# Graph attention with residual, normalisation and quantised feed-forward over grouped graphs

A Trainium2 kernel in raw Bass, and a series of changes to it. Each change is traced through the code, then its result is given.

The kernel works through NG groups of four graphs, with group data double-buffered by half and the stages of neighbouring groups overlapped. A preparation phase transposes and multiplies the weights, then `steps` runs the pipelined body, and each compute engine's `finish` drains the last groups as t = NG - 1, t1 = NG and t2 = NG + 1. The tensor engine makes scores, attention outputs and feed-forward products in PSUM, and the banks `ring_w[n]` serve the y, o and z results in turn. The scalar engine does exponentials, casts and normalisation, the vector engine does masks, sums, low-order parts and quantisation, and GPSIMD does products, norm coefficients and bias adds. Every engine has its own instruction stream, and counting semaphores awaited at values derived from the step order them.

## The inputs

The reference program's inputs, by name, type and shape:

~~~text
x: float32 [64, 128, 384]
adj: int32 [64, 128, 128]
L0_gnn_W1: float32 [384, 384]
L0_gnn_b1: float32 [384]
L0_gnn_W2: float32 [384, 384]
L0_gnn_b2: float32 [384]
L0_gnn_W3: float32 [384, 384]
L0_gnn_b3: float32 [384]
L0_gnn_W4: float32 [384, 384]
L0_gnn_b4: float32 [384]
L0_ffn_weight_t: int8 [384, 384]
L0_ffn_bias: float32 [384]
~~~

## The kernel

This version passes the check below. Parts that the changes do not touch are left out, as marked.

~~~python
from contextlib import ExitStack
import concourse.bass as bass
from concourse import mybir
ALU = mybir.AluOpType
ACT = mybir.ActivationFunctionType
AX = mybir.AxisListType
F32 = mybir.dt.float32
F16 = mybir.dt.float16
BF16 = mybir.dt.bfloat16
I32 = mybir.dt.int32
U32 = mybir.dt.uint32
EPS = 1e-5
SCALE = 28.0
NEG = -1e9
KEEP = 3e38
ACT_SCALE = 0.02
EFF_SCALE = ACT_SCALE * 0.01
MAGIC = 1.5 * 2.0**23
XS = 16.0
PS = 4096.0
DIA, NOSELF, PRIOR = range(3)
BY_Y, BY_A, BY_V = range(3)
TINY = 1e-20
# ... lines 24 to 35 left out
def build(nc, x, adj, W1, b1, W2, b2, W3, b3, W4, b4, Wq, bias, out):
    B, P, D = x.shape
    G = 4
    NG = B // G
    C = D // P
    Y2 = D + 1
    assert P == 128 and D % P == 0 and B % (2 * G) == 0 and D < 512
    with ExitStack() as ctx:
        def sb(name, shape, dt=F32):
            return ctx.enter_context(nc.sbuf_tensor(name, shape, dt))
        def sem(name):
            return ctx.enter_context(nc.semaphore(name))
        def sems(name, n):
            return [sem(f"{name}{i}") for i in range(n)]
        ps = ctx.enter_context(nc.psum_tensor("ps", [P, 8, 512], F32))
# ... lines 51 to 146 left out
        nm2 = sb("nm2", [P, G])
        xq = sb("xq", [P, G, D], BF16)
        xqt = sb("xqt", [P, G, C, P], BF16)
        flat_w = w_in[:].rearrange("p n c d -> p (n c d)")
        o_t = flat_w[:, 0:2 * G * D].rearrange("p (s g d) -> p s g d", s=2, g=G)
        v2 = flat_w[:, 2 * G * D:3 * G * D].rearrange("p (g d) -> p g d", g=G)
        w_loaded = sems("w_loaded", 4)
        b9_loaded = sem("b9_loaded")
        b_loaded = sem("b_loaded")
        wq_loaded = sem("wq_loaded")
        ident_zero = sem("ident_zero")
        ident_ready = sem("ident_ready")
        ident_cast = sem("ident_cast")
# ... lines 160 to 245 left out
        def last(eng):
            return [Step(eng, NG + k, True) for k in (-1, 0, 1)]
        def slot_count(t, half, ahead):
            odd = (half + ahead) % 2
            if t.peeled:
                return 16 * ((t.value + ahead - odd) // 2 + 1)
            return (t.value + (ahead - odd + 2)) * 8
        block = ctx.enter_context(nc.Block())
        @block.sync
        def _(sp):
            def load(t, half, ahead):
                g, slot = t.value + ahead, (half + ahead) % 2
                sp.dma_start(x_t[:, slot], x_dram[g] if isinstance(g, int) else
                             x_dram[bass.ds(g, 1)].rearrange("k n g d -> (k n) g d")
                             ).then_inc(x_loaded[slot], 16)
                sp.dma_start(adj_t[:, slot], adj_dram[g] if isinstance(g, int) else
                             adj_dram[bass.ds(g, 1)].rearrange("k n g m -> (k n) g m")
                             ).then_inc(adj_loaded[slot], 16)
            first = Step(sp, 0, True)
            for n, w in ((3, W4), (2, W3), (1, W2), (0, W1)):
                sp.dma_start(w_in[:, n, :, 0:D], w.rearrange("(c p) d -> p c d", p=P)
                             ).then_inc(w_loaded[n], 16)
            load(first, 0, 0)
            load(first, 0, 1)
            sp.dma_start(wq_in[:], Wq.rearrange("(c p) m -> p c m", p=P)).then_inc(wq_loaded, 16)
            def step(t, half, b, c):
                if not (t.peeled and t.value + 2 >= NG):
                    sp.wait_ge(xb_done, t + 1)
                    sp.wait_ge(keep_done, t + 1)
                    sp.wait_ge(masked_done, t + 1)
                    load(t, half, 2)
                if c:
                    g = t.value - 2
                    for i in range(G):
                        sp.wait_ge(out_done[i], t - 1)
                    dst = out_dram[g] if isinstance(g, int) else \
                        out_dram[bass.ds(g, 1)].rearrange("k n g d -> (k n) g d")
                    sp.dma_start(dst, o_t[:, half]).then_inc(stored[half], 16)
            def finish():
                for g in (NG - 3, NG - 2):
                    for i in range(G):
                        sp.wait_ge(out_done[i], g + 1)
                    sp.dma_start(out_dram[g], o_t[:, g % 2]).then_inc(stored[g % 2], 16)
                for i in range(G):
                    sp.wait_ge(out_done[i], NG)
                    sp.dma_start(out_dram[NG - 1, :, i], o_t[:, 1, i]).then_inc(stored[1], 16)
                sp.wait_ge(stored[0], 16 * (NG // 2))
                sp.wait_ge(stored[1], 16 * (NG // 2 + G - 1))
            steps(sp, step)
            finish()
        @block.tensor
        def _(pe):
            def prep():
                bank = [0]
                def take():
                    i = bank[0]
                    if i >= 8:
                        pe.wait_ge(prep_sb, i - 7)
                    bank[0] += 1
                    return ps[:, i % 8, :]
                def summed(acc, width, stationary, moving):
                    for k in range(C):
                        mm = pe.matmul(acc[:, 0:width], stationary(k), moving(k),
                                       start=(k == 0), stop=(k == C - 1))
                    mm.then_inc(prep_pe, 1)
                pe.wait_ge(ident_ready, 1)
                for n in (3, 2):
                    pe.wait_ge(w_loaded[n], 16)
                    for i in range(C):
                        acc = take()
                        for k in range(C):
                            mm = pe.transpose(acc[:, P * k:P * (k + 1)],
                                              w_in[:, n, k, P * i:P * (i + 1)], ident[:])
                        mm.then_inc(prep_pe, 1)
                pe.wait_ge(b9_loaded, 16 * 3)
                pe.transpose(take()[:, 0:3 * C], b9[:], ident[0:3 * C, 0:3 * C]).then_inc(prep_pe, 1)
                pe.wait_ge(prep_sb, C)
                for i in range(C):
                    summed(take(), D, lambda k: w_in[:, 2, k, P * i:P * (i + 1)], lambda k: w4t[:, k, :])
                pe.wait_ge(w_loaded[0], 16)
                pe.wait_ge(w_loaded[1], 16)
                pe.wait_ge(prep_sb, 2 * C + 1)
                for i in range(C):
                    summed(take(), D + 1, lambda k: w_in[:, 0, k, P * i:P * (i + 1)],
                           lambda k: w_in[:, 1, k, :])
                pe.wait_ge(bwide_ready, 2)
                summed(take(), D + 1, lambda k: bwide[:, 0, k, :], lambda k: w_in[:, 1, k, :])
                pe.wait_ge(prep_sb, 2 + 3 * C)
                transposes_x(Step(pe, -1, True), False)
                summed(take(), D, lambda k: bwide[:, 1, k, :], lambda k: w4t[:, k, :])
                pe.wait_ge(prep_sb, 3 + 4 * C)
                pe.wait_ge(yw_ready, 1)
                pe.wait_ge(ident_cast, 1)
            def product(acc, pairs, opens=True, closes=True):
                for n, (st, mv) in enumerate(pairs):
                    mm = pe.matmul(acc, st, mv, start=(opens and n == 0), stop=(closes and n == len(pairs) - 1))
                return mm
            def transpose_x(chunk):
                for i in range(G):
                    mm = pe.transpose(xt_bank[chunk][:, P * i:P * (i + 1)],
                                      xn[:, i, P * chunk:P * (chunk + 1)], ident[:])
                mm.then_inc(xt_ps[chunk], 1)
            def y_unit(half, n):
                i, second = divmod(n, 2)
# ... lines 350 to 357 left out
            def q_unit(half, j):
# ... lines 359 to 363 left out
                product(q_bank[j], pairs).then_inc(q_ps[j], 1)
            def z_unit(i):
                product(ring_w[i][:, 0:D], [(xqt[:, i, k, :], wq[:, k, :]) for k in range(C)]
                        ).then_inc(z_ps[i], 1)
# ... lines 368 to 378 left out
            def transposes_x(t, b):
                pe.wait_ge(xn_done, t + 2)
                pe.wait_ge(ft_done, t + 0)
                transpose_x(0)
                pe.wait_ge(q_lo_done[1], t + 1)
                transpose_x(1)
                if b:
                    pe.wait_ge(gt_lo_done, t + 0)
                else:
                    pe.wait_ge(q_lo_done[0], t + 1)
                transpose_x(2)
# ... lines 390 to 395 left out
            def p_t(t, late=0):
                pe.wait_ge(pn_done, t + 0)
                for i in range(G):
                    mm = pe.transpose(pt_bank[late][:, P * i:P * (i + 1)], pn[:, i, :], ident[:])
                mm.then_inc(pt_ps, 1)
            def f_t(t, late=0):
                pe.wait_ge(f_lo_done, t + 0)
                for h in range(2):
                    for i in range(G):
                        mm = pe.transpose(ft_bank[late][:, P * (G * h + i):P * (G * h + i + 1)],
                                          f_hl[:, h, i, :], ident16[:])
                mm.then_inc(ft_ps, 1)
            def pf_t(t, late=0):
                pe.wait_ge(pt_lo_done, t + 0)
                for i in range(G):
                    rows = slice(P * i, P * (i + 1))
                    mm = product(gt_bank[late][:, rows], [
                        (f_hl[:, 0, i, :], pt_hi[:, rows]), (f_hl[:, 0, i, :], pt_lo[:, rows]),
                        (f_hl[:, 1, i, :], pt_hi[:, rows])])
                mm.then_inc(gt_ps, 1)
# ... lines 416 to 451 left out
            def z_units(t, units):
                for n in units:
                    pe.wait_ge(xqt_done[n // 2], t - 1)
                    pe.wait_ge(y_lo_done[4 + n], t + 1)
                    z_unit(n)
            def o_units(t, half, c):
                pe.wait_ge(ft_done, t + 0)
                pe.wait_ge(gt_lo_done, t + 0)
                pe.wait_ge(y_lo_done[2 * G - 1], t + 0)
                for n in range(G):
                    if c:
                        pe.wait_ge(out_done[n], t - 1)
                    else:
                        pe.wait_ge(y_lo_done[4 + n], t + 1)
                    o_unit(half, n)
            def step(t, half, b, c):
# ... lines 468 to 472 left out
                if b:
                    pe.wait_ge(scores_read, t + 0)
                    p_t(t)
                    if c:
                        pe.wait_ge(xqt_done[0], t - 1)
                    f_t(t)
                pe.wait_ge(xqt_done[1], t - 1)
                q_unit(half, 1)
                if b:
                    pe.wait_ge(q_lo_done[0], t + 1)
                    pf_t(t)
                pe.wait_ge(pt_lo_done, t + 0)
                q_unit(half, 2)
                transposes_x(t, b)
# ... lines 487 to 489 left out
            def finish():
                t, t1, t2 = last(pe)
                ys_and_q0(t, 1, True, True)
                pe.wait_ge(xqt_done[1], t - 1)
                q_unit(1, 1)
                pe.wait_ge(scores_read, t + 0)
                q_unit(1, 2)
                pe.wait_ge(xqt_done[0], t - 1)
                p_t(t, 1)
                pe.wait_ge(q_lo_done[0], t + 1)
                f_t(t, 1)
                scores(t, 1)
                pe.wait_ge(q_lo_done[1], t + 1)
                pf_t(t, 1)
                z_units(t, range(G))
                o_units(t, 1, True)
                pe.wait_ge(pt_lo_done, t1 - 1)
                p_t(t1, 1)
                pe.wait_ge(ft_done, t1 - 1)
                f_t(t1, 1)
                pe.wait_ge(gt_lo_done, t1 - 1)
                pf_t(t1, 1)
                pe.wait_ge(ft_done, t1 + 0)
                for n in range(G):
                    pe.wait_ge(x1_done[n], t1 - 1)
                    product(ring_w[n][:, 0:D], o_pairs(0, n)[0], closes=False)
                pe.wait_ge(gt_lo_done, t1 + 0)
                for n in range(G):
                    product(ring_w[n][:, 0:D], o_pairs(0, n)[1], opens=False).then_inc(o_ps[n], 1)
                pe.wait_ge(xq_done, t1 - 1)
                quantised_t(0)
                quantised_t(1)
                for n in range(G):
                    pe.wait_ge(xqt_done[n // 2], t1 - 1)
                    pe.wait_ge(x1_done[n], t1 + 0)
                    z_unit(n)
                for h in range(2):
                    pe.wait_ge(xq_done, t2 - 1 + h)
                    quantised_t(h)
                    for n in (2 * h, 2 * h + 1):
                        pe.wait_ge(xqt_done[h], t2 - 1)
                        pe.wait_ge(out_done[n], t2 - 2)
                        z_unit(n)
            prep()
# ... lines 534 to 536 left out
        def _(act):
# ... lines 538 to 543 left out
            def prep():
                n = [0]
                def copy(dst, last=True):
                    acc = ps[:, n[0] % 8, 0:dst.shape[-1]]
                    act.wait_ge(prep_pe, n[0] + 1)
                    n[0] += 1
                    nc.scalar.activation(dst, acc, ACT.Copy).then_inc(prep_sb, 1)
                for i in range(C):
                    copy(w4t[:, i])
                for i in range(C):
                    copy(y32[:, i, 0:D])
                act.wait_ge(w_loaded[1], 16)
                act.wait_ge(prep_pe, 2 * C + 1)
                nc.scalar.activation(w_in[:, 1, :, D], ps[:, 2 * C, C:2 * C], ACT.Copy)
                copy(bcol[:].rearrange("p n c -> p (n c)"))
                for i in range(C):
                    copy(y32[:, i, D:2 * D])
                act.wait_ge(y_scale_ready, 1)
                for i in range(C):
                    nc.scalar.activation(yw_hi[:, i, 0:2 * D], y32[:, i], ACT.Copy,
                                         scale=w_scale[:, BY_Y:BY_Y + 1]).then_inc(yw_hi_ready, 1)
                for i in range(C):
                    copy(a32[:, i])
                copy(c32[:])
                xt_high(Step(act, -1, True), 1)
                copy(b3w4[:])
                act.wait_ge(scales_ready, 1)
                nc.scalar.activation(a_hi[:], a32[:, :, 0:D], ACT.Copy,
                                     scale=w_scale[:, BY_A:BY_A + 1]).then_inc(a_hi_ready, 1)
                act.wait_ge(wq_loaded, 16)
                nc.scalar.activation(
                    wq[:].rearrange("p c d -> p (c d)"),
                    wq_in[:].rearrange("p c d -> p (c d)").bitcast(mybir.dt.int8), ACT.Copy
                    ).then_inc(wq_ready, 1)
            def bounds(t, half):
                act.wait_ge(keep_done, t + 1)
                act.wait_ge(scores_read, t + 0)
                nc.scalar.activation(bound[:, 0], keep0[:, half], ACT.Identity, bias=neg_s[:], scale=KEEP)
                nc.scalar.activation(bound[:, 1], keep1[:], ACT.Identity, bias=neg_s[:],
                                     scale=KEEP).then_inc(bound_done, 1)
            def y_high(t, half, n):
                i, second = divmod(n, 2)
                lo, hi = (D, D + Y2) if second else (0, D)
                act.wait_ge(y_ps[n], t + 1)
                nc.scalar.activation(y_hi[:, half, i, lo:hi], ring_w[n % 4][:, 0:hi - lo],
                                     ACT.Copy).then_inc(y_hi_done[n], 1)
            def exps(t, kind):
                for i in range(G):
                    ins = nc.scalar.activation(ex[:, kind, i], masked[:, kind, i], ACT.Exp,
                                               bias=ebias[:, kind, i:i + 1], scale=k_att[:],
                                               accum_out=esum[:, kind, i:i + 1])
                ins.then_inc(ex_done[kind], 1)
            def exps_att(t, kind):
                act.wait_ge(ebias_done, t + 0)
                act.wait_ge((u_done, None, pn_done)[kind and 2], t - 1)
                act.wait_ge((rsum2_done, None, rsum_done)[kind and 2], t - 1)
                exps(t, kind)
            def xt_high(t, half):
                act.wait_ge(s_ps, t + 0)
                for k in range(C):
                    act.wait_ge(xt_ps[k], t + 2)
                    nc.scalar.activation(xt_hi[:, 1 - half, k, :], xt_bank[k], ACT.Copy
                                         ).then_inc(xt_hi_done[k], 1)
# ... lines 607 to 612 left out
            def exp_fused(t):
                act.wait_ge(u_done, t + 0)
                act.wait_ge(rr_done, t + 0)
                act.wait_ge(f2_done, t - 1)
                for i in range(G):
                    ins = nc.scalar.activation(fexp[:, i], u[:, i], ACT.Exp, scale=rr[:, i:i + 1])
                ins.then_inc(fexp_done, 1)
            def exp_prior(t):
                act.wait_ge(pbias_done, t + 1)
                act.wait_ge(u_done, t + 0)
                act.wait_ge(rsum2_done, t + 0)
                exps(t, PRIOR)
            def norm50(half, graphs):
                for i in graphs:
                    ins = nc.scalar.activation(v2[:, i], x1[:, half, i], ACT.Identity,
                                               bias=nm2[:, i:i + 1], scale=rs2[:, i:i + 1])
                ins.then_inc(v2_done, 1)
            def quantised_sb(t):
                act.wait_ge(z_ps[G - 1], t - 2)
                for h in range(2):
                    act.wait_ge(xqt_ps[h], t - 1)
                    nc.scalar.activation(
                        xqt[:, 2 * h:2 * h + 2].rearrange("p g c m -> p (g c m)"),
                        u_bank[h][:, 0:2 * D], ACT.Copy).then_inc(xqt_done[h], 1)
            def f_high(t):
                act.wait_ge(fn_done, t + 0)
                act.wait_ge(gt_ps, t - 1)
                act.wait_ge(ft_ps, t - 1)
                nc.scalar.activation(f_hl[:, 0], fn[:], ACT.Copy, scale=PS).then_inc(f_hi_done, 1)
            def p_t_high(t, late=0):
                act.wait_ge(pt_ps, t + 0)
                nc.scalar.activation(pt_hi[:], pt_bank[late], ACT.Copy, scale=PS).then_inc(pt_hi_done, 1)
            def f_t_sb(t, late=0):
                act.wait_ge(ft_ps, t + 0)
                act.wait_ge(o_ps[G - 1], t - 1)
                nc.scalar.activation(ft_hl[:].rearrange("p h g m -> p (h g m)"),
                                     ft_bank[late], ACT.Copy).then_inc(ft_done, 1)
            def pf_t_high(t, late=0):
                act.wait_ge(gt_ps, t + 0)
                nc.scalar.activation(gt_hi[:], gt_bank[late], ACT.Copy, scale=1.0 / PS
                                     ).then_inc(gt_hi_done, 1)
            def to_q0(t, half, b, c):
                act.wait_ge(o_ps[G - 1], t - 1)
                y_high(t, half, 0)
                if c:
                    act.wait_ge(nm2_done, t - 1)
                    act.wait_ge(xq_done, t - 2)
                    norm50(half, range(G))
                y_high(t, half, 1)
# ... lines 662 to 690 left out
            def finish():
                t, t1, t2 = last(act)
                to_q0(t, 1, True, True)
                q_high(t, 1)
                q_high(t, 2)
                p_t_high(t, 1)
                f_t_sb(t, 1)
                exp_prior(t)
                pf_t_high(t, 1)
                exps_att(t1, DIA)
                exps_att(t1, NOSELF)
                exp_fused(t1)
                p_t_high(t1, 1)
                f_high(t1)
                f_t_sb(t1, 1)
                pf_t_high(t1, 1)
                act.wait_ge(nm2_done, t1 - 1)
                act.wait_ge(xq_done, t1 - 2)
                norm50(0, range(G))
                quantised_sb(t1)
                act.wait_ge(xq_done, t2 - 2)
                for h in range(2):
                    act.wait_ge(nm2_done, t2 - 1 + h)
                    norm50(1, (2 * h, 2 * h + 1))
                quantised_sb(t2)
# ... lines 716 to 719 left out
        def _(dve):
            chained = [0]
            def chain(ins):
                chained[0] += 1
                ins.then_inc(prep_chain, 1)
                dve.wait_ge(prep_chain, chained[0])
            def stats1(t, half, ahead, i):
# ... lines 727 to 730 left out
                if i == G - 1:
                    ins.then_inc(st1_done, 1)
            def means1(t, ahead):
                dve.wait_ge(ident_ready, 1)
                dve.wait_ge(st1_done, t + (ahead + 1))
                for i in range(G):
                    ins = nc.vector.bn_aggr(mv1[:, i], st1[:, i])
                ins.then_inc(mv1_done, 1)
            def keeps(t, half):
                dve.wait_ge(adj_loaded[half], slot_count(t, half, 0))
                dve.wait_ge(bound_done, t + 0)
                nc.vector.tensor_scalar(keep0[:, half], adj_t[:, half], 0.0, None, ALU.not_equal)
                nc.vector.tensor_scalar(keep1[:], adj_t[:, half], 1.0, None, ALU.not_equal
                                        ).then_inc(keep_done, 1)
            def prep():
                chain(nc.vector.memset(mhalf[:], -0.5))
                dve.wait_ge(ident_ready, 1)
                nc.vector.tensor_copy(ident16[:], ident[:])
                nc.vector.tensor_copy(identb[:], ident[:]).then_inc(ident_cast, 1)
                def greatest(n, src):
                    return nc.vector.tensor_reduce(wmax[:, n:n + 1], src, AX.X, ALU.max,
                                                   apply_absolute_value=True)
                for i in range(C):
                    dve.wait_ge(prep_sb, C + 1 + i)
                    greatest(i, y32[:, i, 0:D])
                dve.wait_ge(prep_sb, 2 * C + 1)
                for n, src in enumerate((0, 2)):
                    nc.vector.tensor_copy(bwide[:, n], bcol[:, src].rearrange("p (c o) -> p c o", o=1)
# ... lines 759 to 763 left out
                for i in range(C):
                    dve.wait_ge(prep_sb, 2 + 2 * C + i)
                    ins = greatest(C + i, y32[:, i, D:2 * D])
                ins.then_inc(y_max_ready, 1)
                def scales(lo, hi):
                    chain(nc.vector.tensor_scalar(top[:, lo:hi], top[:, lo:hi], TINY, None, ALU.max))
# ... lines 770 to 776 left out
                for i in range(C):
                    dve.wait_ge(yw_hi_ready, i + 1)
                    ins = nc.vector.scalar_tensor_tensor(
                        yw_lo[:, i, 0:2 * D], y32[:, i], w_scale[:, BY_Y:BY_Y + 1], yw_hi[:, i, 0:2 * D],
                        ALU.mult, ALU.subtract)
                ins.then_inc(yw_ready, 1)
                for i in range(C):
                    dve.wait_ge(prep_sb, 2 + 3 * C + i)
                    greatest(2 * C + i, a32[:, i, 0:D])
                greatest(3 * C + 1, a32[:, :, D])
                dve.wait_ge(prep_sb, 2 + 4 * C)
                greatest(3 * C, c32[:, 0:D]).then_inc(a_max_ready, 1)
                xt_low(Step(dve, -1, True), 1)
                dve.wait_ge(a_max_shared, 1)
                nc.vector.tensor_copy(top[:, BY_V:BY_V + 1], wmax_all[:, 3 * C + 1:3 * C + 2])
                chain(nc.vector.tensor_reduce(top[:, BY_A:BY_A + 1], wmax_all[:, 2 * C:3 * C + 1], AX.X,
                                              ALU.max))
                chain(scales(BY_A, BY_V + 1))
                pow_a, rpow_a = pow2[:, BY_A:BY_A + 1], rpow2[:, BY_A:BY_A + 1]
# ... lines 796 to 812 left out
                nc.vector.tensor_scalar(c_s[:], c_col[:], scale_a, XS, ALU.mult, ALU.mult
                                        ).then_inc(scales_ready, 1)
                dve.wait_ge(prep_sb, 3 + 4 * C)
                dve.wait_ge(b_loaded, 16 * 3)
                chain(nc.vector.tensor_tensor(b34[:], b3w4[:], brow[:, 0, :], ALU.add))
                nc.vector.tensor_tensor(b34[:], b34[:], brow[:, 1, :], ALU.add).then_inc(b34_ready, 1)
                dve.wait_ge(a_hi_ready, 1)
                nc.vector.scalar_tensor_tensor(a_lo[:], a32[:, :, 0:D], scale_a, a_hi[:],
                                               ALU.mult, ALU.subtract).then_inc(a_ready, 1)
                dve.wait_ge(scales_ready, 1)
            def y_low(t, half, n):
                i, second = divmod(n, 2)
                lo, hi = (D, D + Y2) if second else (0, D)
                dve.wait_ge(y_hi_done[n], t + 1)
                nc.vector.tensor_tensor(y_lo[:, half, i, lo:hi], ring_w[n % 4][:, 0:hi - lo],
                                        y_hi[:, half, i, lo:hi], ALU.subtract).then_inc(y_lo_done[n], 1)
            def final(t, half, n):
                dve.wait_ge(z_ps[n], t - 1)
                nc.vector.scalar_tensor_tensor(o_t[:, half, n], ring_w[n][:, 0:D], EFF_SCALE,
                                               o_t[:, half, n], ALU.mult, ALU.add).then_inc(out_done[n], 1)
            def x1_rows(t, half, n):
                dve.wait_ge(o_ps[n], t + 0)
                nc.vector.scalar_tensor_tensor(x1[:, 1 - half, n], ring_w[n][:, 0:D], k_out[:],
                                               xb[:, 1 - half, n], ALU.mult, ALU.add).then_inc(x1_done[n], 1)
            def row_stats(t, prev, n, closes=False):
                dve.wait_ge(x1_done[n], t + 0)
                ins = nc.vector.bn_stats(st2[:, n], x1[:, prev, n])
                if closes:
                    ins.then_inc(st2_done, 1)
            def q_low(t, j):
                dve.wait_ge(q_hi_done[j], t + 1)
                nc.vector.scalar_tensor_tensor(q_lo[:, j, :], q_bank[j], c_s[:, j:j + 1],
                                               q_hi[:, j, :], ALU.add, ALU.subtract).then_inc(q_lo_done[j], 1)
            def xt_low(t, half):
                for k in range(C):
                    dve.wait_ge(xt_hi_done[k], t + 2)
                    nc.vector.tensor_tensor(xt_lo[:, 1 - half, k, :], xt_bank[k],
                                            xt_hi[:, 1 - half, k, :], ALU.subtract
                                            ).then_inc(xt_lo_done[k], 1)
            def masked_scores(t, prev):
                dve.wait_ge(s_ps, t + 0)
                dve.wait_ge(ex_done[DIA], t - 1)
                dve.wait_ge(ex_done[NOSELF], t - 1)
                sc = s_bank.rearrange("p (g m) -> p g m", g=G)
                nc.vector.tensor_tensor(masked[:, DIA], sc, bound[:, 0], ALU.min)
                nc.vector.tensor_tensor(masked[:, NOSELF], sc, bound[:, 1], ALU.min
                                        ).then_inc(scores_read, 1)
                nc.vector.tensor_tensor(rsum_hl[:], y_hi[:, prev, :, 2 * D], y_lo[:, prev, :, 2 * D],
                                        ALU.add).then_inc(rhl_done, 1)
                dve.wait_ge(scores_read, t + 0)
                nc.vector.tensor_reduce(mx[:], masked[:, DIA:NOSELF + 1], AX.X, ALU.max).then_inc(mx_done, 1)
                dve.wait_ge(rhl_done, t + 0)
                nc.vector.tensor_scalar(r2[:], rsum_hl[:].rearrange("p (o g) -> p o g", o=1)
                                        .to_broadcast([P, 2, G]), r_k[:], beta_s[:], ALU.mult, ALU.add
                                        ).then_inc(r2_done, 1)
                dve.wait_ge(r2_done, t + 0)
                dve.wait_ge(mx_done, t + 0)
                nc.vector.tensor_tensor(attmax[:], mx[:], r2[:], ALU.add).then_inc(attmax_done, 1)
                dve.wait_ge(attmax_done, t + 0)
                nc.vector.tensor_tensor(rdiff[:], r2[:], attmax[:], ALU.subtract).then_inc(rdiff_done, 1)
                dve.wait_ge(rdiff_done, t + 0)
                nc.vector.tensor_scalar(ebias[:, DIA:NOSELF + 1], rdiff[:], k_att[:], None, ALU.mult
                                        ).then_inc(ebias_done, 1)
            def prior(t, half):
                dve.wait_ge(bound_done, t + 1)
                dve.wait_ge(ex_done[PRIOR], t + 0)
                nc.vector.scalar_tensor_tensor(masked[:, PRIOR], adj_t[:, half], six_s[:], bound[:, 0],
                                               ALU.mult, ALU.min).then_inc(masked_done, 1)
                dve.wait_ge(masked_done, t + 1)
                nc.vector.tensor_reduce(mx_prior[:], masked[:, PRIOR], AX.X, ALU.max
                                        ).then_inc(mx_prior_done, 1)
                dve.wait_ge(mx_prior_done, t + 1)
                nc.vector.tensor_scalar(allm[:], mx_prior[:], neg_s[:], None, ALU.is_le)
                nc.vector.tensor_scalar(ebias[:, PRIOR], mx_prior[:], k_neg[:], None, ALU.mult
                                        ).then_inc(pbias_done, 1)
            def clip(graphs):
                lo, hi = graphs
                nc.vector.tensor_scalar(v2[:, lo:hi], v2[:, lo:hi], 127.0, -128.0, ALU.min, ALU.max
                                        ).then_inc(vc_done, 1)
            def quantise(graphs):
                lo, hi = graphs
                nc.vector.tensor_scalar(xq[:, lo:hi], v2[:, lo:hi], MAGIC, -MAGIC, ALU.add, ALU.add
                                        ).then_inc(xq_done, 1)
            def sums_dia_prior(t):
                dve.wait_ge(ex_done[DIA], t + 0)
                dve.wait_ge(ex_done[PRIOR], t + 0)
                dve.wait_ge(fexp_done, t - 1)
                nc.vector.reciprocal(rsum[:, DIA], esum[:, DIA])
                nc.vector.reciprocal(rsum[:, PRIOR], esum[:, PRIOR]).then_inc(rsum2_done, 1)
            def sums_product(t):
                dve.wait_ge(rsum2_done, t + 0)
                nc.vector.tensor_tensor(rr[:], rsum[:, DIA], rsum[:, PRIOR], ALU.mult).then_inc(rr_done, 1)
            def sums_noself(t):
                dve.wait_ge(ex_done[NOSELF], t + 0)
                dve.wait_ge(pn_done, t - 1)
                nc.vector.reciprocal(rsum[:, NOSELF], esum[:, NOSELF]).then_inc(rsum_done, 1)
            def fusion(t, prev):
                dve.wait_ge(fexp_done, t + 0)
                dve.wait_ge(fn_done, t - 1)
                for i in range(G):
                    ins = nc.vector.scalar_tensor_tensor(f2[:, i], keep0[:, prev, i], allm[:, i:i + 1],
                                                         fexp[:, i], ALU.max, ALU.mult,
                                                         accum_out=fsum[:, i:i + 1])
                ins.then_inc(f2_done, 1)
                dve.wait_ge(f2_done, t + 0)
                nc.vector.reciprocal(rf[:], fsum[:]).then_inc(rf_done, 1)
            def f_low(t):
                dve.wait_ge(f_hi_done, t + 0)
                nc.vector.scalar_tensor_tensor(f_hl[:, 1], fn[:], PS, f_hl[:, 0], ALU.mult,
                                               ALU.subtract).then_inc(f_lo_done, 1)
            def p_t_low(t, late=0):
                dve.wait_ge(pt_hi_done, t + 0)
                nc.vector.scalar_tensor_tensor(pt_lo[:], pt_bank[late], PS, pt_hi[:], ALU.mult,
                                               ALU.subtract).then_inc(pt_lo_done, 1)
            def pf_t_low(t, late=0):
                dve.wait_ge(gt_hi_done, t + 0)
                nc.vector.scalar_tensor_tensor(gt_lo[:], gt_bank[late], 1.0 / PS, gt_hi[:], ALU.mult,
                                               ALU.subtract).then_inc(gt_lo_done, 1)
            def means2(count, graphs):
                dve.wait_ge(ident_ready, 1)
                dve.wait_ge(st2_done, count)
                for i in graphs:
                    ins = nc.vector.bn_aggr(mv2[:, i], st2[:, i])
                ins.then_inc(mv2_done, 1)
# ... lines 937 to 977 left out
            def step(t, half, b, c):
                prev = 1 - half
                to_q0(t, half, b, c, True)
                if c:
                    dve.wait_ge(x1b_done, t - 1)
                    final(t, half, 0)
                    final(t, half, 1)
# ... lines 985 to 1005 left out
                    row_stats(t, prev, 2)
                    row_stats(t, prev, 3, True)
                    means2(t + 0, range(G))
            def finish():
                t, t1, t2 = last(dve)
                to_q0(t, 1, True, True, False)
                q_low(t, 1)
                prior(t, 1)
                q_low(t, 2)
                p_t_low(t, 1)
                dve.wait_ge(x1b_done, t - 1)
                masked_scores(t1, 1)
                pf_t_low(t, 1)
                for n in range(G):
                    final(t, 1, n)
                sums_dia_prior(t1)
                sums_product(t1)
                dve.wait_ge(xb_done, t + 0)
                dve.wait_ge(ve2_done, t - 1)
                dve.wait_ge(mr2_done, t - 1)
                x1_rows(t, 1, 0)
                x1_rows(t, 1, 1)
                sums_noself(t1)
                x1_rows(t, 1, 2)
                fusion(t1, 1)
                x1_rows(t, 1, 3)
                row_stats(t, 0, 0)
                p_t_low(t1, 1)
                row_stats(t, 0, 1)
                f_low(t1)
                row_stats(t, 0, 2)
                row_stats(t, 0, 3, True)
                means2(t + 0, range(G))
                pf_t_low(t1, 1)
                dve.wait_ge(xb_done, t1 + 0)
                dve.wait_ge(ve2_done, t1 - 1)
                dve.wait_ge(mr2_done, t1 - 1)
                x1_rows(t1, 0, 0)
                dve.wait_ge(v2_done, t1 - 1)
                clip((0, G))
                x1_rows(t1, 0, 1)
                row_stats(t1, 1, 0)
                row_stats(t1, 1, 1, True)
                dve.wait_ge(vc_done, t1 - 1)
                dve.wait_ge(xqt_ps[1], t1 - 2)
                quantise((0, G))
                means2(t1 + 0, (0, 1))
                x1_rows(t1, 0, 2)
                x1_rows(t1, 0, 3)
                row_stats(t1, 1, 2)
                row_stats(t1, 1, 3, True)
                means2(t1 + 1, (2, 3))
                dve.wait_ge(x1b_done, t1 - 1)
                final(t1, 0, 0)
                final(t1, 0, 1)
                for h in range(2):
                    dve.wait_ge(v2_done, t2 - 1 + h)
                    clip((2 * h, 2 * h + 2))
                    dve.wait_ge(vc_done, t2 - 1 + h)
                    dve.wait_ge(xqt_ps[1], t2 - 2)
                    quantise((2 * h, 2 * h + 2))
                    if h == 0:
                        final(t1, 0, 2)
                        final(t1, 0, 3)
                for n in range(G):
                    dve.wait_ge(x1b_done, t2 - 1 + n // 2)
                    final(t2, 1, n)
            prep()
            steps(dve, step)
            finish()
        @block.gpsimd
        def _(pool):
            nc.gpsimd.memset(ident[:], 0.0).then_inc(ident_zero, 1)
            pool.wait_ge(ident_zero, 1)
            nc.gpsimd.affine_select(out=ident[:], in_=ident[:], compare_op=ALU.not_equal, fill=1.0, base=0,
                                    pattern=[[-1, P]], channel_multiplier=1).then_inc(ident_ready, 1)
            def norm_coefficients(mv, ve, rs, mr, nm, mv_done, ve_done, rs_done, mr_done, nm_done, scale,
                                  count, graphs=(0, G)):
                cols = slice(*graphs)
                pool.wait_ge(ident_ready, 1)
                pool.wait_ge(mv_done, count)
                nc.gpsimd.tensor_scalar(ve[:, cols], mv[:, cols, 1], scale**-2, EPS * scale**-2, ALU.mult, ALU.add
# ... lines 1088 to 1091 left out
                nc.gpsimd.tensor_tensor(mr[:, cols], mv[:, cols, 0], rs[:, cols], ALU.mult).then_inc(mr_done, 1)
                pool.wait_ge(ident_ready, 1)
                pool.wait_ge(mr_done, count)
                nc.gpsimd.tensor_scalar(nm[:, cols], mr[:, cols], -1.0, 0.0, ALU.mult, ALU.add).then_inc(nm_done, 1)
# ... lines 1096 to 1107 left out
            def coefficients2(t, count, graphs):
                pool.wait_ge(ident_ready, 1)
                pool.wait_ge(v2_done, t - 2)
                norm_coefficients(mv2, ve2, rs2, mr2, nm2, mv2_done, ve2_done, rs2_done, mr2_done, nm2_done,
                                  1.0 / ACT_SCALE, count, graphs)
            def x1_bias(half, graphs):
                lo, hi = graphs
                nc.gpsimd.tensor_tensor(
                    o_t[:, half, lo:hi], x1[:, half, lo:hi], brow[:, 2, :].rearrange("p (o d) -> p o d", o=1)
                    .to_broadcast([P, hi - lo, D]), ALU.add).then_inc(x1b_done, 1)
            def exps_product(t):
                pool.wait_ge(ex_done[DIA], t + 0)
                pool.wait_ge(ex_done[PRIOR], t + 0)
                pool.wait_ge(fexp_done, t - 1)
                nc.gpsimd.tensor_tensor(u[:], ex[:, DIA], ex[:, PRIOR], ALU.mult).then_inc(u_done, 1)
            def p_norm(t):
                pool.wait_ge(rsum_done, t + 0)
                pool.wait_ge(pt_ps, t - 1)
                nc.gpsimd.tensor_tensor(pn[:], ex[:, NOSELF], rsum[:, NOSELF].rearrange("p (g o) -> p g o", o=1)
                                        .to_broadcast([P, G, P]), ALU.mult).then_inc(pn_done, 1)
            def f_norm(t):
                pool.wait_ge(rf_done, t + 0)
                pool.wait_ge(f_lo_done, t - 1)
                nc.gpsimd.tensor_tensor(fn[:], f2[:], rf[:].rearrange("p (g o) -> p g o", o=1)
                                        .to_broadcast([P, G, P]), ALU.mult).then_inc(fn_done, 1)
            def x_bias(t, half):
                for n in range(G):
                    pool.wait_ge(x1_done[n], t - 1)
                nc.gpsimd.tensor_tensor(
                    xb[:, half], x_t[:, half], b34[:].rearrange("p (o d) -> p o d", o=1)
                    .to_broadcast([P, G, D]), ALU.add).then_inc(xb_done, 1)
# ... lines 1139 to 1153 left out
            def finish():
                t, t1, t2 = last(pool)
                to_f(t, 1, True, True)
                x_bias(t, 1)
                exps_product(t1)
                p_norm(t1)
                f_norm(t1)
                coefficients2(t1, t1 - 1, (0, G))
                pool.wait_ge(stored[0], slot_count(t1, 0, -4))
                x1_bias(0, (0, G))
                for h in range(2):
                    coefficients2(t2, t2 - 1 + h, (2 * h, 2 * h + 2))
                pool.wait_ge(stored[1], slot_count(t2, 1, -4))
                for h in range(2):
                    x1_bias(1, (2 * h, 2 * h + 2))
# ... lines 1169 to 1180 left out
_INS = ['x', 'adj', 'L0_gnn_W1', 'L0_gnn_b1', 'L0_gnn_W2', 'L0_gnn_b2', 'L0_gnn_W3', 'L0_gnn_b3',
        'L0_gnn_W4', 'L0_gnn_b4', 'L0_ffn_weight_t', 'L0_ffn_bias']
def kernel(**inputs):
# ... lines 1184 to 1188 left out
    for name in _INS:
# ... lines 1190 to 1193 left out
        args.append(nc.dram_tensor(name, a.shape, mybir.dt.from_np(a.dtype), kind="ExternalInput").ap())
    args.append(nc.dram_tensor("out", arrays["x"].shape, F32, kind="ExternalOutput").ap())
# ... lines 1196 to 1199 left out
~~~

## The check

Each version is built for the chip and then run in the instruction-level simulator with its race detector on. The run must end, and the outputs must be finite and agree with the reference within bounds. A version can fail by a data race (a PSUM bank conflict among them), a semaphore race, a deadlock, NaN or inf, wrong values, a read of memory that it has not written, or a refusal by the build. The simulator fills memory that was never written with NaN and refuses most reads of bytes that still belong to an earlier tile.

## Change 1, to the kernel above

~~~diff
--- before.py
+++ after.py
@@ -511,7 +511,7 @@
                 pf_t(t1, 1)
                 pe.wait_ge(ft_done, t1 + 0)
                 for n in range(G):
-                    pe.wait_ge(x1_done[n], t1 - 1)
+                    pe.wait_ge(out_done[n], t1 - 2)
                     product(ring_w[n][:, 0:D], o_pairs(0, n)[0], closes=False)
                 pe.wait_ge(gt_lo_done, t1 + 0)
                 for n in range(G):
@@ -622,7 +622,7 @@
                 act.wait_ge(u_done, t + 0)
                 act.wait_ge(rsum2_done, t + 0)
                 exps(t, PRIOR)
-            def norm50(half, graphs):
+            def norm50(half, graphs, closes=True):
                 for i in graphs:
                     ins = nc.scalar.activation(v2[:, i], x1[:, half, i], ACT.Identity,
                                                bias=nm2[:, i:i + 1], scale=rs2[:, i:i + 1])
~~~

In the tensor engine's `finish`, the wait before the first-half `product` into `ring_w[n]` moves from `x1_done[n]` to `out_done[n]`, and `norm50` gains a parameter `closes` that its body does not use. Two things are to be checked: whether `x1_rows` has read `ring_w[n]` before that `product` overwrites it, and whether `v2_done` still rises once for each call of `norm50`.

In `finish`, t is NG - 1 and t1 is NG. `x1_rows(t, 1, n)` reads from `ring_w[n]` what `o_units(t, 1, True)` produced, and `o_units` has already waited for `out_done[n]` at t - 1 = NG - 2. The new wait, `pe.wait_ge(out_done[n], t1 - 2)`, asks for the same NG - 2 and orders nothing new.

Before that `product`, however, the tensor engine passes `f_t(t1, 1)`, which waits for `f_lo_done` at NG. `f_low(t1)` gives that count, and the vector engine's `finish` issues all four `x1_rows(t, 1, n)` ahead of it. The Trainium skill's page "PSUM — Partial Sum Buffer" calls VectorE's queue strict FIFO, so those reads are over once `f_lo_done` is NG. The `product` overwrites only banks already read.

In `norm50`, `ins.then_inc(v2_done, 1)` stands after the loop under no condition, and `closes` has a default and is never read. Each call raises `v2_done` once, so `dve.wait_ge(v2_done, t1 - 1)` and its fellows meet the same counts.

Verdict: it passes the check.

Result: the version passed the check.

## Change 2, on top of change 1

~~~diff
--- before.py
+++ after.py
@@ -501,10 +501,14 @@
                 scores(t, 1)
                 pe.wait_ge(q_lo_done[1], t + 1)
                 pf_t(t, 1)
-                z_units(t, range(G))
-                o_units(t, 1, True)
-                pe.wait_ge(pt_lo_done, t1 - 1)
-                p_t(t1, 1)
+                o_units(t, 1, False)
+                for n in range(G):
+                    if n == G // 2:
+                        pe.wait_ge(pt_lo_done, t1 - 1)
+                        p_t(t1, 1)
+                    pe.wait_ge(xqt_done[n // 2], t - 1)
+                    pe.wait_ge(x1_done[n], t + 0)
+                    z_unit(n)
                 pe.wait_ge(ft_done, t1 - 1)
                 f_t(t1, 1)
                 pe.wait_ge(gt_lo_done, t1 - 1)
@@ -626,7 +630,8 @@
                 for i in graphs:
                     ins = nc.scalar.activation(v2[:, i], x1[:, half, i], ACT.Identity,
                                                bias=nm2[:, i:i + 1], scale=rs2[:, i:i + 1])
-                ins.then_inc(v2_done, 1)
+                if closes:
+                    ins.then_inc(v2_done, 1)
             def quantised_sb(t):
                 act.wait_ge(z_ps[G - 1], t - 2)
                 for h in range(2):
@@ -702,11 +707,12 @@
                 exp_fused(t1)
                 p_t_high(t1, 1)
                 f_high(t1)
+                act.wait_ge(nm2_done, t1 - 1)
+                act.wait_ge(xq_done, t1 - 2)
+                norm50(0, (0, 1), False)
                 f_t_sb(t1, 1)
                 pf_t_high(t1, 1)
-                act.wait_ge(nm2_done, t1 - 1)
-                act.wait_ge(xq_done, t1 - 2)
-                norm50(0, range(G))
+                norm50(0, (2, 3))
                 quantised_sb(t1)
                 act.wait_ge(xq_done, t2 - 2)
                 for h in range(2):
@@ -849,7 +855,7 @@
                     nc.vector.tensor_tensor(xt_lo[:, 1 - half, k, :], xt_bank[k],
                                             xt_hi[:, 1 - half, k, :], ALU.subtract
                                             ).then_inc(xt_lo_done[k], 1)
-            def masked_scores(t, prev):
+            def masked_scores(t, prev, between=None):
                 dve.wait_ge(s_ps, t + 0)
                 dve.wait_ge(ex_done[DIA], t - 1)
                 dve.wait_ge(ex_done[NOSELF], t - 1)
@@ -857,6 +863,8 @@
                 nc.vector.tensor_tensor(masked[:, DIA], sc, bound[:, 0], ALU.min)
                 nc.vector.tensor_tensor(masked[:, NOSELF], sc, bound[:, 1], ALU.min
                                         ).then_inc(scores_read, 1)
+                if between:
+                    between()
                 nc.vector.tensor_tensor(rsum_hl[:], y_hi[:, prev, :, 2 * D], y_lo[:, prev, :, 2 * D],
                                         ALU.add).then_inc(rhl_done, 1)
                 dve.wait_ge(scores_read, t + 0)
@@ -1009,64 +1017,62 @@
             def finish():
                 t, t1, t2 = last(dve)
                 to_q0(t, 1, True, True, False)
+                prior(t, 1)
                 q_low(t, 1)
-                prior(t, 1)
                 q_low(t, 2)
                 p_t_low(t, 1)
                 dve.wait_ge(x1b_done, t - 1)
-                masked_scores(t1, 1)
-                pf_t_low(t, 1)
-                for n in range(G):
-                    final(t, 1, n)
-                sums_dia_prior(t1)
-                sums_product(t1)
+                masked_scores(t1, 1, lambda: pf_t_low(t, 1))
                 dve.wait_ge(xb_done, t + 0)
                 dve.wait_ge(ve2_done, t - 1)
                 dve.wait_ge(mr2_done, t - 1)
                 x1_rows(t, 1, 0)
                 x1_rows(t, 1, 1)
+                x1_rows(t, 1, 2)
+                row_stats(t, 0, 0)
+                sums_dia_prior(t1)
+                sums_product(t1)
+                x1_rows(t, 1, 3)
+                row_stats(t, 0, 1)
+                row_stats(t, 0, 2)
                 sums_noself(t1)
-                x1_rows(t, 1, 2)
-                fusion(t1, 1)
-                x1_rows(t, 1, 3)
-                row_stats(t, 0, 0)
-                p_t_low(t1, 1)
-                row_stats(t, 0, 1)
-                f_low(t1)
-                row_stats(t, 0, 2)
                 row_stats(t, 0, 3, True)
                 means2(t + 0, range(G))
+                fusion(t1, 1)
+                final(t, 1, 0)
+                final(t, 1, 1)
+                p_t_low(t1, 1)
+                f_low(t1)
+                final(t, 1, 2)
+                final(t, 1, 3)
                 pf_t_low(t1, 1)
                 dve.wait_ge(xb_done, t1 + 0)
                 dve.wait_ge(ve2_done, t1 - 1)
                 dve.wait_ge(mr2_done, t1 - 1)
-                x1_rows(t1, 0, 0)
                 dve.wait_ge(v2_done, t1 - 1)
                 clip((0, G))
+                dve.wait_ge(vc_done, t1 - 1)
+                dve.wait_ge(xqt_ps[1], t1 - 2)
+                quantise((0, G))
+                x1_rows(t1, 0, 0)
                 x1_rows(t1, 0, 1)
                 row_stats(t1, 1, 0)
                 row_stats(t1, 1, 1, True)
-                dve.wait_ge(vc_done, t1 - 1)
-                dve.wait_ge(xqt_ps[1], t1 - 2)
-                quantise((0, G))
                 means2(t1 + 0, (0, 1))
                 x1_rows(t1, 0, 2)
                 x1_rows(t1, 0, 3)
                 row_stats(t1, 1, 2)
                 row_stats(t1, 1, 3, True)
                 means2(t1 + 1, (2, 3))
-                dve.wait_ge(x1b_done, t1 - 1)
-                final(t1, 0, 0)
-                final(t1, 0, 1)
                 for h in range(2):
                     dve.wait_ge(v2_done, t2 - 1 + h)
                     clip((2 * h, 2 * h + 2))
                     dve.wait_ge(vc_done, t2 - 1 + h)
                     dve.wait_ge(xqt_ps[1], t2 - 2)
                     quantise((2 * h, 2 * h + 2))
-                    if h == 0:
-                        final(t1, 0, 2)
-                        final(t1, 0, 3)
+                    dve.wait_ge(x1b_done, t1 - 1)
+                    final(t1, 0, 2 * h)
+                    final(t1, 0, 2 * h + 1)
                 for n in range(G):
                     dve.wait_ge(x1b_done, t2 - 1 + n // 2)
                     final(t2, 1, n)
@@ -1157,8 +1163,8 @@
                 x_bias(t, 1)
                 exps_product(t1)
                 p_norm(t1)
+                coefficients2(t1, t1 - 1, (0, G))
                 f_norm(t1)
-                coefficients2(t1, t1 - 1, (0, G))
                 pool.wait_ge(stored[0], slot_count(t1, 0, -4))
                 x1_bias(0, (0, G))
                 for h in range(2):
~~~

The change reorders the `finish` sequences of the tensor, scalar, vector and GPSIMD engines, runs `o_units` before the z units, and splits one `norm50` call in two. Two things are to be checked: whether every `ring_w[n]` result is read before the next `o_units`, `z_unit` or `product` write replaces it, and whether the new orders leave no cycle of waits among the engines.

With t = NG - 1 and t1 = NG, `o_units(t, 1, False)` waits for `y_lo_done[4 + n]` at NG, so the y result in `ring_w[n]` has been read. `z_unit(n)` waits for `x1_done[n]` at NG - 1, from `x1_rows(t, 1, n)`. The `product` waits for `out_done[n]` at NG - 2, from `final(t, 1, n)`. The following z units wait for `x1_done[n]` at NG, then `out_done[n]` at NG - 1. Every overwrite stands behind its reader.

`final(t, 1, 0)` needs `z_unit(0)`, released by `x1_rows(t, 1, 0)`, earlier on the vector engine. `z_unit(2)` stands behind `p_t(t1, 1)`, whose `pn_done` follows `sums_noself(t1)`, also ahead of every `final`. `coefficients2(t1, t1 - 1, (0, G))` precedes `f_norm(t1)` and needs `means2(t + 0, range(G))`, which precedes `fusion(t1, 1)`. `norm50(0, (0, 1), False)` awaits those coefficients and an older `xq_done`; `norm50(0, (2, 3))` alone raises `v2_done`, to NG - 1. `quantise` then precedes `x1_rows(t1, 0, 0)` and awaits `xqt_ps[1]` at the older NG - 2. `o_units` awaits `gt_lo_done` at NG - 1 from `pf_t_low(t, 1)`, which `masked_scores` issues ahead of `x1_rows(t, 1, 0)`. Each wait points to earlier work, so no circle closes.

Verdict: it passes the check.

Result: the version passed the check.

## Change 3, on top of change 2

~~~diff
--- before.py
+++ after.py
@@ -262,7 +262,10 @@
                              adj_dram[bass.ds(g, 1)].rearrange("k n g m -> (k n) g m")
                              ).then_inc(adj_loaded[slot], 16)
             first = Step(sp, 0, True)
-            for n, w in ((3, W4), (2, W3), (1, W2), (0, W1)):
+            for n, w in ((3, W4), (2, W3)):
+                for k in range(C):
+                    sp.dma_start(w_in[:, n, k, 0:D], w[P * k:P * (k + 1), :]).then_inc(w_loaded[n], 16)
+            for n, w in ((1, W2), (0, W1)):
                 sp.dma_start(w_in[:, n, :, 0:D], w.rearrange("(c p) d -> p c d", p=P)
                              ).then_inc(w_loaded[n], 16)
             load(first, 0, 0)
@@ -310,13 +313,14 @@
                     mm.then_inc(prep_pe, 1)
                 pe.wait_ge(ident_ready, 1)
                 for n in (3, 2):
-                    pe.wait_ge(w_loaded[n], 16)
-                    for i in range(C):
-                        acc = take()
-                        for k in range(C):
-                            mm = pe.transpose(acc[:, P * k:P * (k + 1)],
+                    accs = [take() for i in range(C)]
+                    for k in range(C):
+                        pe.wait_ge(w_loaded[n], 16 * (k + 1))
+                        for i in range(C):
+                            mm = pe.transpose(accs[i][:, P * k:P * (k + 1)],
                                               w_in[:, n, k, P * i:P * (i + 1)], ident[:])
-                        mm.then_inc(prep_pe, 1)
+                            if k == C - 1:
+                                mm.then_inc(prep_pe, 1)
                 pe.wait_ge(b9_loaded, 16 * 3)
                 pe.transpose(take()[:, 0:3 * C], b9[:], ident[0:3 * C, 0:3 * C]).then_inc(prep_pe, 1)
                 pe.wait_ge(prep_sb, C)
@@ -328,10 +332,10 @@
                 for i in range(C):
                     summed(take(), D + 1, lambda k: w_in[:, 0, k, P * i:P * (i + 1)],
                            lambda k: w_in[:, 1, k, :])
+                pe.wait_ge(prep_sb, 2 + 3 * C)
+                transposes_x(Step(pe, -1, True), False)
                 pe.wait_ge(bwide_ready, 2)
                 summed(take(), D + 1, lambda k: bwide[:, 0, k, :], lambda k: w_in[:, 1, k, :])
-                pe.wait_ge(prep_sb, 2 + 3 * C)
-                transposes_x(Step(pe, -1, True), False)
                 summed(take(), D, lambda k: bwide[:, 1, k, :], lambda k: w4t[:, k, :])
                 pe.wait_ge(prep_sb, 3 + 4 * C)
                 pe.wait_ge(yw_ready, 1)
@@ -568,8 +572,8 @@
                                          scale=w_scale[:, BY_Y:BY_Y + 1]).then_inc(yw_hi_ready, 1)
                 for i in range(C):
                     copy(a32[:, i])
+                xt_high(Step(act, -1, True), 1)
                 copy(c32[:])
-                xt_high(Step(act, -1, True), 1)
                 copy(b3w4[:])
                 act.wait_ge(scales_ready, 1)
                 nc.scalar.activation(a_hi[:], a32[:, :, 0:D], ACT.Copy,
@@ -790,9 +794,9 @@
                     dve.wait_ge(prep_sb, 2 + 3 * C + i)
                     greatest(2 * C + i, a32[:, i, 0:D])
                 greatest(3 * C + 1, a32[:, :, D])
+                xt_low(Step(dve, -1, True), 1)
                 dve.wait_ge(prep_sb, 2 + 4 * C)
                 greatest(3 * C, c32[:, 0:D]).then_inc(a_max_ready, 1)
-                xt_low(Step(dve, -1, True), 1)
                 dve.wait_ge(a_max_shared, 1)
                 nc.vector.tensor_copy(top[:, BY_V:BY_V + 1], wmax_all[:, 3 * C + 1:3 * C + 2])
                 chain(nc.vector.tensor_reduce(top[:, BY_A:BY_A + 1], wmax_all[:, 2 * C:3 * C + 1], AX.X,
~~~

The change loads W4 and W3 in `C` pieces counted on `w_loaded[n]`, transposes piece by piece, and moves `transposes_x`, `xt_high` and `xt_low` earlier in `prep`. Two things are to be checked: whether the moved x work leaves no cycle of waits among the engines, and whether `w_loaded[n]` reaching `16 * (k + 1)` proves that piece `k` of `w_in` has landed.

`transposes_x` handles chunks 0, 1 and 2, so C is 3. It now follows `pe.wait_ge(prep_sb, 2 + 3 * C)`, 11, which is the first a32 copy. The tensor engine runs it before the `summed` for c32, the scalar engine runs `xt_high` before `copy(c32[:])`, and the vector engine runs `xt_low` before its wait for `prep_sb` at 14, c32's copy. These three engines take the x work and c32 in one order, so they close no circle with each other.

For n = 3 the sync engine issues three `dma_start` calls with no wait between them, each with `.then_inc(w_loaded[n], 16)`. The tensor engine waits for 16, 32 and 48. The Trainium skill's page "DMA: Bandwidth & Descriptors" says the 16 are separate increments from engines that finish independently, and that DMAs in flight on one semaphore fill each other's counts. Eight engines done with pieces 0 and 1 already make 16, while the other eight still owe piece 0. The first wait, on `w_loaded[3]` at 16, can thus pass before `w_in[:, 3, 0]` has landed: a semaphore race.

Verdict: it fails with a semaphore race.

Result: the version failed with a semaphore race.

~~~text
SemaphoreRace: PE (I-189) waits for semaphore $103 w_loaded3 >= 16, which can be met by SP (I-52) (incremented it to 16) and also by SP (I-54) (incremented it to 48): on hardware the wait may pass after either.
~~~
